# A change to a kernel

A Trainium2 kernel in Tile. Each change is traced through the code before it is run; then its result is given, and at the end why.

## The inputs

From the reference program:

~~~python
kernel_name = 'mk_gnn_ffn_d4_gnn_r32_64c004'
~~~

The reference program's inputs, by name, type and shape:

~~~text
x: float32 [3125, 256]
src: int32 [50000]
dst: int32 [50000]
edge_attr_4: float32 [50000, 4]
edge_attr_8: float32 [50000, 8]
L0_gnn_W: float32 [256, 256]
L0_gnn_a: float32 [512]
L0_ffn_router_w: float32 [32, 256]
L0_ffn_router_b: float32 [32]
L0_ffn_W1: float32 [32, 256, 64]
L0_ffn_b1: float32 [32, 64]
L0_ffn_W2: float32 [32, 64, 256]
L0_ffn_b2: float32 [32, 256]
L1_gnn_w1_s: float32 [64, 64]
L1_gnn_w1_v: float32 [64, 64]
L1_gnn_wsc_s: float32 [64, 64]
L1_gnn_wsc_v: float32 [64, 64]
L1_gnn_w2_s: float32 [128, 64]
L1_gnn_w2_v: float32 [128, 64]
L1_gnn_fc_w1: float32 [8, 64]
L1_gnn_fc_w2: float32 [64, 64]
L1_gnn_fc_w3: float32 [64, 256]
L1_gnn_g_s: float32 [64]
L1_gnn_g_v: float32 [64]
L1_ffn_router_w1: float32 [256, 128]
L1_ffn_router_b1: float32 [128]
L1_ffn_router_w2: float32 [128, 6]
L1_ffn_router_b2: float32 [6]
L1_ffn_expert_w1: float32 [6, 256, 256]
L1_ffn_expert_b1: float32 [6, 256]
L1_ffn_expert_w2: float32 [6, 256, 256]
L1_ffn_expert_b2: float32 [6, 256]
L1_ffn_expert_w3: float32 [6, 256, 256]
L1_ffn_expert_b3: float32 [6, 256]
L2_gnn_Wq: float32 [256, 256]
L2_gnn_bq: float32 [256]
L2_gnn_Wk: float32 [256, 256]
L2_gnn_bk: float32 [256]
L2_gnn_Wv: float32 [256, 256]
L2_gnn_bv: float32 [256]
L2_gnn_Wo: float32 [256, 256]
L2_gnn_bo: float32 [256]
L2_gnn_W1: float32 [256, 512]
L2_gnn_b1: float32 [512]
L2_gnn_W2: float32 [512, 256]
L2_gnn_b2: float32 [256]
L2_gnn_g1: float32 [256]
L2_gnn_be1: float32 [256]
L2_gnn_g2: float32 [256]
L2_gnn_be2: float32 [256]
L2_ffn_Wr: float32 [256, 8]
L2_ffn_br: float32 [8]
L2_ffn_W1: float32 [8, 256, 256]
L2_ffn_b1: float32 [8, 256]
L2_ffn_g1: float32 [8, 256]
L2_ffn_be1: float32 [8, 256]
L2_ffn_m1: float32 [8, 256]
L2_ffn_v1: float32 [8, 256]
L2_ffn_W2: float32 [8, 256, 256]
L2_ffn_b2: float32 [8, 256]
L2_ffn_g2: float32 [8, 256]
L2_ffn_be2: float32 [8, 256]
L2_ffn_m2: float32 [8, 256]
L2_ffn_v2: float32 [8, 256]
L2_ffn_Wo: float32 [8, 256, 256]
L2_ffn_bo: float32 [8, 256]
L3_gnn_W: float32 [4, 256, 64]
L3_gnn_att: float32 [4, 128]
L3_ffn_router_w: float32 [8, 256]
L3_ffn_w1: float32 [8, 256, 256]
L3_ffn_b1: float32 [8, 256]
L3_ffn_w2: float32 [8, 256, 256]
L3_ffn_b2: float32 [8, 256]
~~~

## The kernel

This version passes the check below. Parts that the changes do not touch are left out, as marked.

~~~python
import math
from contextlib import ExitStack
import numpy as np
import concourse.bass as bass
import concourse.tile as tile
from concourse import mybir
from concourse.masks import make_identity
F32 = mybir.dt.float32
BF16 = mybir.dt.bfloat16
I32 = mybir.dt.int32
U32 = mybir.dt.uint32
AF = mybir.ActivationFunctionType
OP = mybir.AluOpType
# ... lines 14 to 16 left out
P = 128
N = 3125
NT = 25
NP = NT * P
D = 256
E = 50000
ET = 392
# ... lines 24 to 29 left out
NH = 4
HD = 64
# ... lines 32 to 34 left out
class Net:
# ... lines 36 to 38 left out
    def pool(self, ctx, name, bufs=1, space=None):
        kw = {} if space is None else {"space": space}
        return ctx.enter_context(self.tc.tile_pool(name=name, bufs=bufs, **kw))
    def load(self, dst, src):
        self.nc.sync.dma_start(out=dst, in_=src)
    def rows(self, ap, n):
        return bass.AP(tensor=ap.tensor, offset=ap.offset, ap=[[0, P], [1, n]])
    def evac(self, dst, src):
        self.flip ^= 1
        if self.flip:
            self.nc.vector.tensor_copy(dst, src)
        else:
            self.nc.scalar.copy(dst, src)
# ... lines 52 to 58 left out
        mv = pool.tile([P, NT, 2], F32, name=f"mv_{key}")
# ... lines 60 to 67 left out
    def normalize(self, dst, src, st, t):
        mv, rstd = st
# ... lines 70 to 72 left out
    def transpose_rows(self, psum, dst, src, t, tag="tp"):
# ... lines 74 to 91 left out
        for t0 in range(0, NT, 4):
# ... lines 93 to 153 left out
            py = psum.tile([P, D], F32, name="py", bufs=2)
# ... lines 155 to 159 left out
            ph = psum.tile([P, 512], F32, name="ph", bufs=3)
# ... lines 161 to 170 left out
            py = psum.tile([P, D], F32, name="py", bufs=2)
# ... lines 172 to 176 left out
    def start(self, ctx):
# ... lines 178 to 198 left out
        self.before = const.tile([P, P], F32, name="before")
        nc.vector.tensor_scalar(self.before, before_i, 0.0, None, op0=OP.is_lt)
        dram = self.pool(ctx, "dram", 1, DRAM)
        self.count = dram.tile([ATT_DRAM + P, 1], F32, name="count")
        self.bias = dram.tile([NP, NP], F32, name="bias")
        self.ytab = dram.tile([NP, D], F32, name="ytab")
# ... lines 205 to 277 left out
    def gnn0(self, ctx):
# ... lines 279 to 287 left out
        with ExitStack() as c:
            tp = self.pool(c, "g0t")
            work = self.pool(c, "g0tw", 2)
            xT, _ = self.ln_T(c, tp, "g0")
            psum = self.pool(c, "g0tp", 2, PSUM)
            for t in range(NT):
                ph = psum.tile([P, D], F32, name="ph")
# ... lines 295 to 308 left out
        psum = self.pool(ctx, "g0p", 1, PSUM)
# ... lines 310 to 341 left out
    def ffn0(self, ctx):
# ... lines 343 to 366 left out
        xT, _ = self.ln_T(ctx, pool, "f0")
# ... lines 368 to 391 left out
        work = self.pool(ctx, "f0w", 1)
        psum = self.pool(ctx, "f0p", 1, PSUM)
# ... lines 394 to 399 left out
                ph = psum.tile([P, 512], F32, name="ph", bufs=3)
# ... lines 401 to 510 left out
        work = self.pool(c, "msw", 2)
        psum = self.pool(c, "msp", 1, PSUM)
# ... lines 513 to 603 left out
    def ffn1(self, ctx):
# ... lines 605 to 622 left out
        xT, _ = self.ln_T(ctx, pool, "f1")
        with ExitStack() as c:
# ... lines 625 to 628 left out
                ph = psum.tile([P, 512], F32, name="ph")
# ... lines 630 to 639 left out
            ww = tp.tile([P, NT, 2], F32, name="ww")
# ... lines 641 to 648 left out
        work = self.pool(ctx, "f1w", 2)
        psum = self.pool(ctx, "f1p", 2, PSUM)
# ... lines 651 to 670 left out
        nc.scalar.activation(s, s, AF.Exp, bias=b0, accum_out=den)
# ... lines 672 to 684 left out
        nc.vector.tensor_scalar(dst, pa, den, None, op0=OP.mult)
# ... lines 686 to 698 left out
    def gnn2(self, ctx):
# ... lines 700 to 715 left out
        with ExitStack() as c:
# ... lines 717 to 720 left out
            with ExitStack() as c2:
# ... lines 722 to 741 left out
                for b0, wd in BLOCKS:
                    hT = work.tile([P, 2, 512], F32, name="hT", bufs=2)
                    for t in range(b0 // P, (b0 + wd) // P):
                        o = t * P - b0
                        hn = work.tile([P, D], F32, name="hn")
# ... lines 747 to 759 left out
                            ph = psum.tile([P, 512], F32, name="ph")
# ... lines 761 to 770 left out
            for i in range(NT):
                bt = self.load_bias(work, i)
                hn = work.tile([P, NH, HD], F32, name="hn")
# ... lines 774 to 814 left out
        work = self.pool(ctx, "g2fw", 2)
        psum = self.pool(ctx, "g2fp", 2, PSUM)
# ... lines 817 to 822 left out
        for b0, wd in BLOCKS:
            hT = work.tile([P, 2, 512], F32, name="hT")
            ts = range(b0 // P, (b0 + wd) // P)
            for t in ts:
                o = t * P - b0
                hn = work.tile([P, D], F32, name="hn", bufs=3)
# ... lines 829 to 839 left out
                ph = psum.tile([P, 512], F32, name="ph")
# ... lines 841 to 847 left out
                py = psum.tile([P, D], F32, name="py")
# ... lines 849 to 851 left out
    def ffn2(self, ctx):
# ... lines 853 to 860 left out
        for b, g, be, m, v in (("b1", "g1", "be1", "m1", "v1"), ("b2", "g2", "be2", "m2", "v2")):
            shift, scale, be, m, v = col(b), col(g), col(be), col(m), col(v)
# ... lines 863 to 875 left out
        xT, _ = self.ln_T(ctx, pool, "f2")
# ... lines 877 to 883 left out
        work = self.pool(ctx, "f2w", 2)
        psum = self.pool(ctx, "f2p", 2, PSUM)
# ... lines 886 to 900 left out
    def gnn3(self, ctx):
# ... lines 902 to 906 left out
        with ExitStack() as c:
# ... lines 908 to 912 left out
            at = tp.tile([P, 2, NH, HD], F32, name="at")
# ... lines 914 to 919 left out
            xT, _ = self.ln_T(c, tp, "g3")
# ... lines 921 to 939 left out
        work = self.pool(ctx, "g3w", 2)
        psum = self.pool(ctx, "g3p", 1, PSUM)
# ... lines 942 to 965 left out
    def ffn3(self, ctx):
# ... lines 967 to 977 left out
        with ExitStack() as c:
# ... lines 979 to 989 left out
            ww = tp.tile([P, NT, 2], F32, name="ww")
# ... lines 991 to 998 left out
        work = self.pool(ctx, "f3w", 2)
        psum = self.pool(ctx, "f3p", 2, PSUM)
# ... lines 1001 to 1027 left out
NB = 25
BN = 125
# ... lines 1030 to 1038 left out
XG = 5
ECH = 391
STAGES = ((98, 0, 3), (196, 3, 6), (270, 6, 9), (330, 9, 11), (370, 11, 13), (ECH, 13, CAP))
FILL = 14
PS = (slice(0, 112), slice(112, BN))
# ... lines 1044 to 1046 left out
SYNC = mybir.DependencyInfo(mybir.DependencyClass.Sync, mybir.DependencyReason.DATA)
class Fast:
# ... lines 1049 to 1052 left out
    def pool(self, ctx, name, bufs=1, space=None):
        kw = {} if space is None else {"space": space}
        return ctx.enter_context(self.tc.tile_pool(name=name, bufs=bufs, **kw))
    def load(self, dst, src):
        self.nc.sync.dma_start(out=dst, in_=src)
# ... lines 1058 to 1060 left out
    def rows(self, ap, n, off=0):
        return bass.AP(tensor=ap.tensor, offset=ap.offset + off, ap=[[0, P], [1, n]])
    def evac(self, dst, src):
        self.flip ^= 1
        if self.flip:
            self.nc.vector.tensor_copy(dst, src)
        else:
            self.nc.scalar.copy(dst, src)
# ... lines 1069 to 1203 left out
    def meta_rows(self, meta, pool):
# ... lines 1205 to 1207 left out
        for n in ("src", "dst"):
            i = pool.tile([P, ET], I32, name=f"{n}i")
            self.load(i, self.a[n])
            f.append(pool.tile([P, ET], F32, name=f"{n}f"))
# ... lines 1212 to 1221 left out
    def places(self, work, psum, k0, k1):
        nc = self.nc
        for c0 in range(k0, k1, 19):
# ... lines 1225 to 1229 left out
            pp = psum.tile([P, 19, 26], F32, name="ps", bufs=2)[:, :n, :]
# ... lines 1231 to 1234 left out
            ps = work.tile([P, 19], F32, name="pps", bufs=2)[:, :n]
            nc.vector.tensor_reduce(ps, pf, AX.X, OP.add)
            nc.vector.tensor_copy(self.pos[:, c0 : c0 + n], ps)
    def hrows(self, tp, work, psum, srow):
# ... lines 1239 to 1243 left out
        rs = self.rsqrt_v(tp, v, "h")
        mr = tp.tile([P, NB], F32, name="hmr")
# ... lines 1246 to 1253 left out
            pw = psum.tile([P, 258], F32, name="ph", bufs=2)
# ... lines 1255 to 1258 left out
            pa = psum.tile([P, 258], F32, name="ph", bufs=2)
# ... lines 1260 to 1275 left out
            ph = psum.tile([P, 258], F32, name="ph", bufs=2)
# ... lines 1277 to 1284 left out
        pt = psum.tile([P, 258], F32, name="ph", bufs=2)
# ... lines 1286 to 1335 left out
    def gnn0(self, ctx):
# ... lines 1337 to 1353 left out
        work = self.pool(ctx, "g0w", 2)
# ... lines 1355 to 1358 left out
        def bucket(i, b):
            _, s0, s1 = STAGES[i]
# ... lines 1361 to 1363 left out
            ld = nc.sync.dma_start(
                out=rd[:, :n, :], in_=self.list[r0 : r0 + n * P, :HEAD].rearrange("(p c) f -> p c f", c=n))
            tc.declare_no_dep(ld.ins, group=f"late{i}", reason="rows behind these slots")
            for st in before[i]:
                tc.add_manual_dep(ld.ins, st, SYNC, reason="the rows of these slots")
# ... lines 1369 to 1384 left out
            pa = bp.tile([P, 258], F32, name="ps", bufs=deep["pa"])
# ... lines 1386 to 1408 left out
        before, sent = {}, []
        def loads(g):
            e0 = g * 8 * P
            at = win.tile([16, 4 * P], F32, name="at", bufs=2)
# ... lines 1413 to 1430 left out
            nc.tensor.matmul(p1, self.w1, S.pop(("at", g)), start=True, stop=True)
# ... lines 1432 to 1447 left out
        def send(g, c0):
# ... lines 1449 to 1458 left out
                ph = wpsum.tile([P, 258], F32, name="ph", bufs=2)
# ... lines 1460 to 1465 left out
            for c in range(2):
                nc.scalar.activation(wv[:, c, 1::2, :], pv[:, c, 1::2, :], AF.Copy,
                                     scale=self.meta[:, k0 + 4 * c, 2:3])
# ... lines 1469 to 1491 left out
        todo, live, routes = [], [], []
        npad = self.pad.shape[1]
        self.places(win, wpsum, 0, 16)
        rows = self.hrows(pool, win, wpsum, srow)
        for i in range(NW + 3):
# ... lines 1497 to 1505 left out
            for c0 in range(4):
# ... lines 1507 to 1514 left out
                if len(todo) + len(live):
                    live = self.advance(todo, live, 1 if c0 < 3 or len(todo) > 25 else 0)
# ... lines 1517 to 1520 left out
        while live:
            live = self.advance(todo, live, 0)
# ... lines 1523 to 1526 left out
        while todo or live or routes:
            live = self.advance(todo, live, 1)
            if routes and next(routes[0], self) is self:
                routes.pop(0)
    def advance(self, todo, live, n):
        live = live + [todo.pop(0) for _ in range(min(n, len(todo)))]
        return [t for t in live if next(t, self) is not self]
# ... lines 1534 to 1541 left out
        for _ in range(3):
# ... lines 1543 to 1551 left out
        nc.vector.tensor_scalar(dst, dst, big, None, op0=OP.add)
        nc.vector.tensor_scalar(dst, dst, big, None, op0=OP.subtract)
# ... lines 1554 to 1563 left out
    def norm_rows(self, work, t0, key):
        nc = self.nc
        mv = work.tile([P, XG, 2], F32, name=f"{key}mv", bufs=2)
# ... lines 1567 to 1573 left out
    def put_rows(self, table, t0, rows):
        self.nc.sync.dma_start(out=table[t0 * P : (t0 + XG) * P].rearrange("(t p) f -> p t f", p=P), in_=rows)
# ... lines 1576 to 1594 left out
    def route0(self, work, psum, t0):
        nc, tc = self.nc, self.tc
        mv, rs = self.norm_rows(work, t0, "r0")
# ... lines 1598 to 1600 left out
        mr = work.tile([P, XG], F32, name="mr0", bufs=2)
        nc.vector.scalar_tensor_tensor(mr, mv[:, :, 0], -1.0, rs, op0=OP.mult, op1=OP.mult)
        pl = psum.tile([P, XG, 32], F32, name="pa", bufs=1)
        for k in range(XG):
            xk = xn[:, k, :]
            nc.scalar.activation(xk, self.x[t0 + k], AF.Identity, bias=mr[:, k : k + 1], scale=rs[:, k : k + 1])
# ... lines 1607 to 1610 left out
            nc.scalar.copy(xT, pt)
# ... lines 1612 to 1615 left out
        self.put_rows(self.xt0, t0, xn)
# ... lines 1617 to 1639 left out
        for k in range(XG):
# ... lines 1641 to 1643 left out
            tc.declare_no_dep(st.ins, group="ids0", reason="other rows")
            tc.add_to_no_dep_group("ids0", st.ins)
            self.last0.append(st.ins.name)
    def ffn0(self, ctx):
# ... lines 1648 to 1650 left out
        psum = self.pool(ctx, "f0p", 2, PSUM)
        work = self.pool(ctx, "f0w", 3)
        ytab = self.dram.tile([T0 * P, D], F32, name="y0")
# ... lines 1654 to 1659 left out
        nc.vector.tensor_tensor(tst, tend, nt, OP.subtract)
        nc.vector.tensor_scalar(tst, tst, float(P), None, op0=OP.mult)
        idt = pool.tile([T0, P], F32, name="idt")
        ld = nc.gpsimd.indirect_dma_start(
            out=idt, out_offset=None, in_=self.ids0.rearrange("(r p) o -> r (p o)", p=P),
            in_offset=bass.IndirectOffsetOnAxis(ap=lx, axis=0))
        for n in self.last0[-24:]:
            tc.add_manual_dep(ld.ins, n, SYNC, reason="the nodes' rows")
# ... lines 1668 to 1678 left out
        for k in range(3):
            h = pool.tile([65, P], F32, name=f"hT{k}")
            nc.vector.memset(h[64:65], 1.0)
            hT.append(h)
        for i in range(T0):
# ... lines 1684 to 1696 left out
            ph = psum.tile([64, P], F32, name="ph", bufs=2)
# ... lines 1698 to 1700 left out
            nc.scalar.activation(h[:64], ph, AF.Relu, bias=w[:64, 384:385])
            py = psum.tile([P, D], F32, name="py", bufs=2)
# ... lines 1703 to 1705 left out
            nc.scalar.dma_start(out=ytab[i * P : (i + 1) * P, :], in_=y)
        live = []
        for t in range(NB):
            g = work.tile([P, D], F32, name="g", bufs=6)
            nc.gpsimd.indirect_dma_start(
                out=g[:BN], out_offset=None, in_=ytab,
                in_offset=bass.IndirectOffsetOnAxis(ap=yi[:BN, t : t + 1], axis=0))
            nc.vector.tensor_tensor(self.x[t][:BN], self.x[t][:BN], g[:BN], OP.add)
            if t % XG == XG - 1 and STOP > 1:
                live.append(self.pre1(work, psum, t - XG + 1))
            live = self.advance([], live, 0)
        while live:
            live = self.advance([], live, 0)
    def start1(self, pool):
# ... lines 1720 to 1723 left out
        for i, (ws, wv) in enumerate((("L1_gnn_w1_s", "L1_gnn_w1_v"), ("L1_gnn_wsc_s", "L1_gnn_wsc_v"))):
# ... lines 1725 to 1739 left out
    def pre1(self, work, psum, t0):
        nc = self.nc
        mv, rs = self.norm_rows(work, t0, "p1")
        yield
        yt = work.tile([P, XG, D], F32, name="yt", bufs=2)
        for k in range(XG):
            x = self.x[t0 + k]
            xn = work.tile([P, D], F32, name="xn1", bufs=3)
            m, r = mv[:, k, 0:1], rs[:, k : k + 1]
            nc.vector.tensor_scalar(xn[:, :64], x[:, :64], m, r, op0=OP.subtract, op1=OP.mult)
            nc.vector.tensor_scalar(
                xn[:, 64:].rearrange("p (d u) -> p d u", d=3), x[:, 64:].rearrange("p (u d) -> p d u", d=3),
                m, r, op0=OP.subtract, op1=OP.mult)
# ... lines 1753 to 1757 left out
            po = psum.tile([P, 2, 2, P], F32, name="py", bufs=2)
            for j in range(2):
                nc.tensor.matmul(po[:, j], xT[:, j, :], self.blk[:, j], start=True, stop=True)
            nc.scalar.copy(yt[:, k, :].rearrange("p (j f) -> p j f", j=2), po[:, :, 0, :])
            nc.scalar.copy(self.sc[:, t0 + k, :].rearrange("p (j f) -> p j f", j=2), po[:, :, 1, :])
            yield
        self.put_rows(self.y1, t0, yt)
# ... lines 1765 to 1770 left out
    def gnn1(self, ctx):
        nc, a, tc = self.nc, self.a, self.tc
        PARTS = ((0, 6), (6, 12), (12, CAP))
        work = self.pool(ctx, "g1w", 2)
        psum = self.pool(ctx, "g1p", 2, PSUM)
        pool = self.pool(ctx, "g1q")
        msg = []
        for k in range(2):
            m = pool.tile([P, 6, 514], F32, name=f"msg{k}")
            nc.gpsimd.memset(m[:, :, 512:], 1.0)
            msg.append(m)
# ... lines 1782 to 1805 left out
        def products(b, part):
# ... lines 1807 to 1814 left out
            mv = m[:, :n, :512].rearrange("p c (j k u) -> p c j k u", j=2, k=4)
            nc.vector.tensor_tensor(mv[:, :, :, 0, :], w[:, :, 0, :, :],
                                    y[:, :, 0:1, :].to_broadcast([P, n, 2, 64]), OP.mult)
            for j in range(2):
                nc.vector.tensor_tensor(mv[:, :, j, 1:, :], y[:, :, 1:, :],
# ... lines 1820 to 1823 left out
            for c in range(n):
                for d in range(3):
                    nc.scalar.activation(s[:, c, d, :], s[:, c, 3, :], AF.Copy,
                                         scale=rd[:, c, 3 + d : 4 + d])
# ... lines 1828 to 1843 left out
        def mid(b):
# ... lines 1845 to 1848 left out
            nc.scalar.copy(m[:BN, 0, :64], pa[:BN, :64])
            nc.scalar.copy(m[:BN, 1:, 64:], pa[:BN, 64:256].rearrange("p (d u) -> p d u", d=3))
            nc.scalar.copy(m[:BN, 1:, :64], pb[:BN, :, 0, :])
            nc.scalar.copy(m[:BN, 0, 64:], pb[:BN, 0, 1, :])
# ... lines 1853 to 1857 left out
        def post(g):
# ... lines 1859 to 1862 left out
            for k in range(XG):
# ... lines 1864 to 1869 left out
                nc.scalar.copy(mT[:, :, :BN], pt[:, :, :BN])
# ... lines 1871 to 1875 left out
                for i, (lo, hi) in enumerate(((0, 64), (64, 256))):
                    junk = work.tile([P, 192], F32, name="junk")
                    nc.scalar.activation(junk[:BN, : hi - lo], o[:BN, k, lo:hi], AF.Square,
                                         scale=(hi - lo) ** -0.5, accum_out=ms[:BN, k, i : i + 1])
# ... lines 1880 to 1896 left out
            routes.append(self.route1(work, psum, g * XG))
        todo, live = [], []
# ... lines 1899 to 1903 left out
        for i, (b, part) in enumerate(steps):
# ... lines 1905 to 1910 left out
            if part[1] == CAP:
                mid(b)
                if b % XG == XG - 1:
                    todo.append(post(b // XG))
            live = self.advance(todo, live, 1)
# ... lines 1916 to 1918 left out
        while todo or live or routes or splits:
            live = self.advance(todo, live, 1)
# ... lines 1921 to 1924 left out
    GS = 256
    NG1 = 2 * N // GS + NE1
    EG = -(-N // GS)
    def route1_start(self, pool, work):
# ... lines 1929 to 1944 left out
        rows = n * self.EG + 1
# ... lines 1946 to 1952 left out
        self.last1 = []
        self.pack1 = self.dram.tile([n, P, 12 * D], F32, name="pack1")
    def split_experts(self, work, pack, names, n):
        nc, a = self.nc, self.a
        for e in range(n):
            for k, name in enumerate(names):
# ... lines 1959 to 1965 left out
    def route1(self, work, psum, t0):
        nc, tc = self.nc, self.tc
        n = self.NE1
        mv, rs = self.norm_rows(work, t0, "q1")
        yield
        xn = work.tile([P, XG, D], F32, name="xnq", bufs=1)
        for k in range(XG):
            xk = xn[:, k, :]
            nc.vector.tensor_scalar(xk, self.x[t0 + k], mv[:, k, 0:1], rs[:, k : k + 1],
                                    op0=OP.subtract, op1=OP.mult)
# ... lines 1976 to 1979 left out
            nc.scalar.copy(xT, pt[:, :2, :])
# ... lines 1981 to 1984 left out
            nc.scalar.activation(rT, pt[:, 2, :], AF.Relu, bias=self.rb1)
# ... lines 1986 to 1988 left out
        self.put_rows(self.xt1, t0, xn)
# ... lines 1990 to 2016 left out
        for k in range(XG):
            for i in range(2):
# ... lines 2019 to 2021 left out
                tc.declare_no_dep(st.ins, group="ids1", reason="other rows")
                tc.add_to_no_dep_group("ids1", st.ins)
                self.last1.append(st.ins.name)
            yield
    def tiles_of(self, pool, psum, cnt, n, size, most, rows, spare=None):
# ... lines 2027 to 2042 left out
        nc.vector.tensor_tensor(li, im, fi, OP.subtract)
        nc.vector.scalar_tensor_tensor(li, ei, float(rows), li, op0=OP.mult, op1=OP.add)
# ... lines 2045 to 2057 left out
    def ffn1(self, ctx):
# ... lines 2059 to 2061 left out
        psum = self.pool(ctx, "f1p", 2, PSUM)
        work = self.pool(ctx, "f1w", 3)
        ytab = self.dram.tile([2 * NB * P + NG1 * GS, D], F32, name="y1e")
# ... lines 2065 to 2068 left out
        eint, lx, _, _ = self.tiles_of(pool, psum, cnt, n, GS, NG1, self.EG, n * self.EG)
        idt = pool.tile([NG1, GS], F32, name="idt")
        ld = nc.gpsimd.indirect_dma_start(
            out=idt, out_offset=None, in_=self.ids1.rearrange("(r p) o -> r (p o)", p=GS),
            in_offset=bass.IndirectOffsetOnAxis(ap=lx, axis=0))
        for s in self.last1[-24:]:
            tc.add_manual_dep(ld.ins, s, SYNC, reason="the rows' places")
# ... lines 2076 to 2090 left out
        for i in range(NG1):
            for _ in range(3 if i > 2 else 0):
# ... lines 2093 to 2114 left out
            nc.scalar.copy(hr[:, 0], pt)
            nc.vector.tensor_tensor(hr[:, 1], pt, hr[:, 0], OP.subtract)
            for l in range(2):
                h = work.tile([P, 2, GS], F32, name="h", bufs=2)
                for m in range(2):
                    ph = psum.tile([P, GS], F32, name="ph", bufs=3)
# ... lines 2121 to 2126 left out
                    nc.scalar.activation(h[:, m, :], ph, AF.Relu, bias=bb[:, l, m : m + 1])
                hr = work.tile([P, 2, 2, GS], F32R, name=f"hr{l}", bufs=2)
                nc.scalar.copy(hr[:, 0], h)
                nc.vector.tensor_tensor(hr[:, 1], h, hr[:, 0], OP.subtract)
            y = work.tile([P, 2, D], F32, name="y")
            for j in range(2):
                py = psum.tile([P, D], F32, name="py", bufs=2)
# ... lines 2134 to 2140 left out
                st = nc.gpsimd.indirect_dma_start(
                    out=ytab, out_offset=bass.IndirectOffsetOnAxis(ap=si[:, j, i : i + 1], axis=0),
                    in_=y[:, j, :], in_offset=None)
                tc.declare_no_dep(st.ins, group="y1e", reason="other rows")
                tc.add_to_no_dep_group("y1e", st.ins)
                self.last1.append(st.ins.name)
            if i == 1:
# ... lines 2148 to 2154 left out
                nc.vector.tensor_tensor(p6, lg[:BN, :, :n], bc, OP.subtract)
                nc.scalar.activation(p6, p6, AF.Exp)
                nc.vector.tensor_reduce(m[:BN], p6, AX.X, OP.add)
                nc.vector.reciprocal(m[:BN], m[:BN])
                nc.vector.tensor_tensor(p6, p6, bc, OP.mult)
                sp = pool.tile([P, NB, 2, n], F32, name="sp")
                nc.vector.tensor_tensor(sp[:BN], pr[:BN, :, None, :n].to_broadcast([BN, NB, 2, n]),
                                        self.oh1[:BN], OP.mult)
                pp = pool.tile([P, NB, 2], F32, name="pp")
                nc.vector.tensor_reduce(pp[:BN], sp[:BN], AX.X, OP.add)
                ww = pool.tile([P, NB, 2], F32, name="ww")
                nc.vector.tensor_tensor(ww[:BN, :, 1], pp[:BN, :, 1], pp[:BN, :, 0], OP.subtract)
                nc.scalar.activation(ww[:BN, :, 1], ww[:BN, :, 1], AF.Exp)
# ... lines 2168 to 2187 stand in the diff
        K = self.KEYS
        cnt = work.tile([P, 54], F32, name="ocnt", bufs=1)
        nc.vector.memset(cnt, 0.0)
        nc.vector.tensor_copy(cnt[:, 1 : NW + 1], self.cnt)
        shift = work.tile([P, 4, P], F32, name="oshift", bufs=1)
        pd = psum.tile([P, NT], F32, name="pc", bufs=1)
        for i, (s, w) in enumerate(((32, 0), (-32, 1), (96, -1), (-96, 2))):
            nc.vector.tensor_scalar(shift[:, i, :], self.dif, float(-s), None, op0=OP.is_equal)
            nc.tensor.matmul(pd, shift[:, i, :], cnt[:, 1 + w : 1 + w + 2 * NT : 2], start=i == 0, stop=i == 3)
        vid = work.tile([P, NT], F32, name="ovid", bufs=1)
        nc.gpsimd.iota(vid, pattern=[[P, NT]], base=0, channel_multiplier=1, allow_small_or_imprecise_dtypes=True)
        row = work.tile([P, NT, 4], F32, name="orow", bufs=1)
# ... lines 2200 to 2217 left out
        nc.vector.tensor_tensor(cum, cum, tot, OP.subtract)
# ... lines 2219 to 2228 left out
        ph = psum.tile([P, K], F32, name="pc", bufs=1)
# ... lines 2230 to 2234 left out
        nc.vector.tensor_tensor(first, first, hist, OP.subtract)
# ... lines 2236 to 2239 left out
        for t0 in range(0, NT, 3):
            n = min(3, NT - t0)
            pr = psum.tile([P, 3, K], F32, name="py", bufs=2)
# ... lines 2243 to 2256 left out
        for t in range(NT):
# ... lines 2258 to 2260 left out
            tc.declare_no_dep(st.ins, group="ordt", reason="other rows")
            tc.add_to_no_dep_group("ordt", st.ins)
            last.append(st.ins.name)
# ... lines 2264 to 2294 left out
        ld = nc.sync.dma_start(out=self.ord, in_=ordt.rearrange("(t p) f -> p t f", p=P))
        for s in last[-24:]:
            tc.add_manual_dep(ld.ins, s, SYNC, reason="the order")
# ... lines 2298 to 2314 left out
    def order_start(self, pool):
# ... lines 2316 to 2320 left out
        self.xq = self.dram.tile([NB * P, 3 * D], F32, name="xq")
        self.kv = self.dram.tile([NB * P, 2 * D], F32, name="kv")
# ... lines 2323 to 2327 left out
    def bias_rows(self, work, dst, row, name, bufs):
# ... lines 2329 to 2331 left out
        for k in range(2):
            self.nc.sync.dma_start(out=dst[k : k + 1, :].bitcast(F32), in_=hl[:, k, :].bitcast(F32))
    def start2(self, pool, work, psum):
# ... lines 2335 to 2337 left out
        for i, n in enumerate("qkv"):
# ... lines 2339 to 2343 left out
        for i, n in enumerate(("g1", "be1")):
# ... lines 2345 to 2347 left out
            pb = psum.tile([P, D], F32, name="py", bufs=2)
# ... lines 2349 to 2351 left out
        nc.vector.tensor_scalar(row[:, :D], row[:, :D], 0.125, None, op0=OP.mult)
        yield
        for k in range(2):
            nc.vector.tensor_scalar(W[:, k], W[:, k], gb[:, 0, k : k + 1], None, op0=OP.mult)
        nc.vector.tensor_scalar(W[:, :, 0, :], W[:, :, 0, :], 0.125, None, op0=OP.mult)
        yield
        self.wqkv = pool.tile([P, 2, 2, 3, D], F32R, name="wqkv")
        self.split(self.wqkv[:, 0], self.wqkv[:, 1], W)
        self.bqkv = pool.tile([2, 3 * D], F32R, name="bqkv")
        self.bias_rows(work, self.bqkv, row, "bhl", 1)
        self.ones2 = pool.tile([2, P], F32R, name="ones2")
        nc.vector.memset(self.ones2.bitcast(F32), 1.0)
# ... lines 2364 to 2388 stand in the diff
                nc.tensor.transpose(pt[:, j, :P], hn[:, j * P : (j + 1) * P], self.ident)
# ... lines 2390 to 2396 stand in the diff
                    for j in range(2):
# ... lines 2398 to 2407 stand in the diff
    def start3(self):
        self.xs = self.dram.tile([NT * P, D], F32, name="xs")
        self.zt = self.dram.tile([NB * P, D + NH], F32, name="zt")
        self.where, self.chunk_tiles = {}, []
        first = 0
        for c, n in enumerate(self.SIZES):
            self.chunk_tiles.append(self.ORDER[first : first + n])
            for k in range(n):
                self.where[self.ORDER[first + k]] = c, k
            first += n
    def chunk_rows(self, table, c):
        first = sum(self.SIZES[:c])
# ... lines 2420 to 2422 left out
    def parts(self, hl, src):
        self.nc.scalar.copy(hl[:, 0], src)
        self.nc.vector.tensor_tensor(hl[:, 1], src, hl[:, 0], OP.subtract)
# ... lines 2426 to 2433 left out
    def norm_chunk(self, work, x, n):
        nc = self.nc
        mv = work.tile([P, self.CT, 2], F32, name="namv", bufs=1)
        for k in range(n):
            st = work.tile([P, 6], F32, name="bnst", bufs=4)
            nc.vector.bn_stats(st, x[:, k, :])
            nc.vector.bn_aggr(mv[:, k, :], st)
        v = work.tile([P, self.CT], F32, name="nav", bufs=1)
        nc.vector.tensor_scalar(v[:, :n], mv[:, :n, 1], EPS, None, op0=OP.add)
        return mv, self.rsqrt_v(work, v[:, :n], "na")
# ... lines 2444 to 2448 left out
    def norm_T(self, work, psum, x, mv, rs, k, hT):
        nc = self.nc
        hn = work.tile([P, D], F32, name="hn", bufs=2)
        nc.vector.tensor_scalar(hn, x[:, k, :], mv[:, k, 0:1], rs[:, k : k + 1], op0=OP.subtract, op1=OP.mult)
        pt = psum.tile([P, 2, P], F32, name="py", bufs=2)
        for j in range(2):
            nc.tensor.transpose(pt[:, j, :], hn[:, j * P : (j + 1) * P], self.ident)
        self.parts(hT[:, :, :, k * P : (k + 1) * P], pt)
        return hn
# ... lines 2458 to 2460 left out
            ph = psum.tile([P, 2 * P], F32, name="ph", bufs=3)
# ... lines 2462 to 2485 left out
    def weights(self, work, pack, e, l, name="we"):
# ... lines 2487 to 2489 left out
    def gnn2(self, ctx):
        nc, a, tc = self.nc, self.a, self.tc
        pool = self.pool(ctx, "g2")
        work = self.pool(ctx, "g2w", 2)
        psum = self.pool(ctx, "g2p", 2, PSUM)
# ... lines 2495 to 2503 left out
        for i, n in enumerate(("g2", "be2")):
            self.load(gb[:, i, :], a[f"L2_gnn_{n}"].rearrange("(k p) -> p k", p=P))
        self.load(b1, a["L2_gnn_b1"])
        pb = psum.tile([P, 2, P], F32, name="py", bufs=2)
# ... lines 2508 to 2536 left out
        def gathers(i):
            t, s0, s1 = steps[i]
            if s0 == 0:
                xg = work.tile([P, 3 * D], F32, name="xg", bufs=5)
                nc.gpsimd.indirect_dma_start(
                    out=xg, out_offset=None, in_=self.xq,
# ... lines 2543 to 2545 left out
            for s in range(s0, s1):
                nc.gpsimd.indirect_dma_start(
                    out=g[:, s - s0, :], out_offset=None, in_=self.kv,
# ... lines 2549 to 2588 left out
        def finish(t):
# ... lines 2590 to 2596 left out
            at = work.tile([P, D], F32, name="at", bufs=2)
            nc.vector.tensor_tensor(at.rearrange("p (h f) -> p h f", h=NH), pa.rearrange("p (h f) -> p h f", h=NH),
# ... lines 2599 to 2601 left out
            for j in range(2):
                nc.tensor.transpose(pt[:, j, :], at[:, j * P : (j + 1) * P], self.ident)
# ... lines 2604 to 2612 left out
            if k == self.SIZES[c] - 1:
                chunks.append(chunk(c))
        def chunk(c):
            xc, hh = XC.pop(c), HH.pop(c)
            n = self.SIZES[c]
            mv, rs = self.norm_chunk(work, hh, n)
            yield
            hT = self.xT_tile(work, n)
            for k in range(n):
                self.norm_T(work, psum, hh, mv, rs, k, hT)
# ... lines 2623 to 2626 left out
            for i in range(2):
                for t0 in pairs:
                    fs[t0, i] = self.hidden(
                        work, psum, lambda z, k, m: w[m // 2][:, z, k, m % 2 * P : (m % 2 + 1) * P], hT, t0, 2 * i,
                        lambda o, p, m: nc.scalar.activation(o, p, AF.Relu, bias=b1[:, m : m + 1]))
# ... lines 2632 to 2634 left out
                py = psum.tile([P, D], F32, name="py", bufs=2)
# ... lines 2636 to 2646 left out
    def softmax_slots(self, work, S, t, lg, mk):
# ... lines 2648 to 2653 left out
        nc.vector.tensor_tensor(lg, lg, m[:, None, :].to_broadcast([P, c, NH]), OP.subtract)
# ... lines 2655 to 2660 left out
    def edge_loop(self, ring, S, gathers, scores, soft, values, finish, chunks):
        steps = self.steps()
        live, pend, part = [], [], 0
        def value():
# ... lines 2665 to 2668 left out
            t, _, s1 = steps[j]
            if s1 == CAPS[t]:
                live.append(finish(t))
        def advance(n):
            live[:] = self.advance([], live, 0)
            for _ in range(n):
                if chunks and next(chunks[0], self) is self:
                    chunks.pop(0)
        for i in range(ring):
            gathers(i)
        left = {c: sum(-(-CAPS[t] // 4) for t in ts) for c, ts in enumerate(self.chunk_tiles)}
        for t in self.ORDER:
            n = -(-CAPS[t] // 4)
            c = self.where[t][0]
            for i in range(n):
                while ("g", part + i) not in S:
                    value()
                scores(part + i)
                for _ in range(4):
                    if pend:
                        value()
                advance(-(-self.chunk_steps // max(left[c] - 2, 1)))
                left[c] -= 1
            while pend:
# ... lines 2693 to 2696 left out
        while pend or live or chunks:
            if pend:
                value()
            advance(1)
    def start_f2(self, pool, work):
# ... lines 2702 to 2708 left out
        for b, g, be, m, v in (("b1", "g1", "be1", "m1", "v1"), ("b2", "g2", "be2", "m2", "v2")):
            shift, scale, be, m, v = col(b), col(g), col(be), col(m), col(v)
            nc.vector.tensor_scalar(v, v, BN_EPS, None, op0=OP.add)
            r = self.rsqrt_v(pool, v, f"f2{b}")
            nc.vector.tensor_tensor(scale, scale, r, OP.mult)
            nc.vector.tensor_tensor(shift, shift, m, OP.subtract)
            nc.vector.tensor_tensor(shift, shift, scale, OP.mult)
            nc.vector.tensor_tensor(shift, shift, be, OP.add)
            norm.append((scale, shift))
# ... lines 2718 to 2722 left out
        def f2(psum, xc, n):
            mv, rs = self.norm_chunk(work, xc, n)
            yield
            xT = self.xT_tile(work, n)
            for k in range(n):
                self.norm_T(work, psum, xc, mv, rs, k, xT)
# ... lines 2729 to 2734 left out
            def bn(l):
                sc, sf = norm[l]
                return lambda e: lambda o, i, m: nc.scalar.activation(
                    o, i, AF.Relu, bias=sf[:, 2 * e + m : 2 * e + m + 1], scale=sc[:, 2 * e + m : 2 * e + m + 1])
# ... lines 2739 to 2744 left out
        py = psum.tile([P, D], F32, name="py", bufs=2)
# ... lines 2746 to 2756 left out
        pl = psum.tile([P, n, 8], F32, name="py", bufs=2)
# ... lines 2758 to 2762 left out
    def softmax_chunk(self, work, lg, n):
# ... lines 2764 to 2767 left out
        nc.vector.tensor_tensor(lg, lg, bc, OP.subtract)
# ... lines 2769 to 2772 left out
    def bias_mix(self, work, psum, xc, cw, b, n):
        nc = self.nc
        for k in range(n):
            pt = psum.tile([P, 2, P], F32, name="py", bufs=2)
            nc.tensor.transpose(pt[:8, 0, :], cw[:, k, :], self.ident)
            wT = work.tile([8, P], F32, name="wT", bufs=2)
            nc.scalar.copy(wT, pt[:8, 0, :])
            py = psum.tile([P, D], F32, name="py", bufs=2)
# ... lines 2781 to 2783 left out
    def start_z(self, pool, work, psum):
        nc, a = self.nc, self.a
        W = pool.tile([P, 2, D + 2 * NH], F32, name="zW")
        at = work.tile([P, 2, NH, HD], F32, name="prod", bufs=3)
        for k in range(2):
            self.load(W[:, k, :D].rearrange("p (h f) -> p h f", h=NH),
                      a["L3_gnn_W"].rearrange("h (k p) f -> k p h f", p=P)[k])
            self.load(at[:, k], bass.AP(tensor=a["L3_gnn_att"].tensor, offset=a["L3_gnn_att"].offset + k * HD,
                                        ap=[[0, P], [2 * HD, NH], [1, HD]]))
        for i in range(2):
            pr = work.tile([P, 2, NH, HD], F32, name="prod", bufs=3)
            nc.vector.tensor_tensor(pr, W[:, :, :D].rearrange("p k (h f) -> p k h f", h=NH),
                                    at[:, i : i + 1].to_broadcast([P, 2, NH, HD]), OP.mult)
            nc.vector.tensor_reduce(W[:, :, D + i * NH : D + (i + 1) * NH], pr, AX.X, OP.add)
        def z3(psum, xc, c):
            n = self.SIZES[c]
            mv, rs = self.norm_chunk(work, xc, n)
            yield
            for k, t in enumerate(self.chunk_tiles[c]):
                hn = work.tile([P, D], F32, name="hn", bufs=2)
                nc.vector.tensor_scalar(hn, xc[:, k, :], mv[:, k, 0:1], rs[:, k : k + 1],
                                        op0=OP.subtract, op1=OP.mult)
                pt = psum.tile([P, 2, P], F32, name="py", bufs=2)
                for j in range(2):
                    nc.tensor.transpose(pt[:, j, :], hn[:, j * P : (j + 1) * P], self.ident)
                hT = work.tile([P, 2, P], F32, name="hT", bufs=2)
                nc.scalar.copy(hT, pt)
                ph = psum.tile([P, D + 2 * NH], F32, name="ph", bufs=3)
# ... lines 2812 to 2814 left out
                nc.scalar.copy(zr, ph[:, : D + NH])
# ... lines 2816 to 2819 left out
                self.tc.declare_no_dep(st.ins, group="zt", reason="other rows")
                self.tc.add_to_no_dep_group("zt", st.ins)
                self.lastz.append(st.ins.name)
                yield
        return z3
    def gnn3(self, ctx):
        nc, a, tc = self.nc, self.a, self.tc
        pool = self.pool(ctx, "g3")
        work = self.pool(ctx, "g3w", 2)
        psum = self.pool(ctx, "g3p", 2, PSUM)
# ... lines 2830 to 2833 left out
        def gathers(i):
            t, s0, s1 = steps[i]
            g = work.tile([P, 4, D + NH], F32, name="zg", bufs=12)
            for s in range(s0, s1):
                ld = nc.gpsimd.indirect_dma_start(
                    out=g[:, s - s0, :], out_offset=None, in_=self.zt,
                    in_offset=bass.IndirectOffsetOnAxis(ap=self.srow[:, OFFS[t] + s : OFFS[t] + s + 1], axis=0))
                if i == 0 and s == 0:
                    for n in self.lastz[-24:]:
                        tc.add_manual_dep(ld.ins, n, SYNC, reason="the rows")
# ... lines 2844 to 2874 left out
        def finish(t):
# ... lines 2876 to 2881 left out
            at = work.tile([P, D], F32, name="at", bufs=2)
            nc.vector.tensor_tensor(at.rearrange("p (h f) -> p h f", h=NH), pa.rearrange("p (h f) -> p h f", h=NH),
                                    r[:, :, None].to_broadcast([P, NH, HD]), OP.mult)
            yield
            nc.gpsimd.tensor_tensor(XC[c][:, k, :], XC[c][:, k, :], at, OP.add)
            if k == self.SIZES[c] - 1:
                chunks.append(chunk(c))
        def chunk(c):
# ... lines 2890 to 2892 left out
            for k, t in enumerate(self.chunk_tiles[c]):
# ... lines 2894 to 2897 left out
                tc.declare_no_dep(st.ins, group="out", reason="other rows")
                tc.add_to_no_dep_group("out", st.ins)
                yield
        self.edge_loop(12, S, gathers, scores, soft, values, finish, chunks)
    def start_f3(self, pool, work):
# ... lines 2903 to 2909 left out
        def f3(psum, xc, n):
            mv, rs = self.norm_chunk(work, xc, n)
            yield
            xT = self.xT_tile(work, n)
            for k in range(n):
                hn = self.norm_T(work, psum, xc, mv, rs, k, xT)
                nc.gpsimd.tensor_tensor(xc[:, k, :], xc[:, k, :], hn, OP.add)
# ... lines 2917 to 2932 left out
            ww = work.tile([P, n, 2], F32, name="ww", bufs=1)
            nc.vector.tensor_tensor(ww, m8[:, :, :2], r[:, :, None].to_broadcast([P, n, 2]), OP.mult)
# ... lines 2935 to 2937 left out
            nc.vector.tensor_tensor(sel, sel, ww[:, :, :, None].to_broadcast([P, n, 2, ne]), OP.mult)
# ... lines 2939 to 2942 left out
            def gelu(e):
                return lambda o, i, m: nc.scalar.activation(o, i, AF.Gelu, bias=b1[:, 2 * e + m : 2 * e + m + 1])
            yield from self.experts(work, psum, xT, xc, cw, n, ne, self.pack3, [gelu])
        return f3
class Slow(Net):
# ... lines 2948 to 2951 left out
    def start(self, ctx, key):
# ... lines 2953 to 2956 left out
        self.before = const.tile([P, P], F32, name="before")
        nc.vector.tensor_scalar(self.before, self.F.dif, 0.0, None, op0=OP.is_lt)
        dram = self.pool(ctx, f"{key}dram", 1, DRAM)
        self.count = dram.tile([ATT_DRAM + P, 1], F32, name="count")
        self.bias = dram.tile([NP, NP], F32, name="bias")
        self.ytab = dram.tile([NP, D], F32, name="ytab")
        self.acc = [dram.tile([NP + P, D + 1], F32, name=f"acc{k}") for k in range(2)]
        self.hmid = dram.tile([NP, D], F32, name="hmid")
    def pieces(self, t):
        v, end = t * P, min(N, (t + 1) * P)
        while v < end:
# ... lines 2968 to 3120 left out
    rows = np.where(v < N, v + v // BN * (P - BN), (v - N) // 3 * BN + v - N + BN)
# ... lines 3122 to 3142 left out
~~~

## The check

Each version is built for the chip and then run in the instruction-level simulator with its race detector on. The run must end, and the outputs must be finite and agree with the reference within bounds. A version can fail by a data race, a semaphore race, a deadlock, NaN or inf, wrong values, a read of memory that it has not written, or a refusal by the build. The simulator fills memory that was never written with NaN and refuses most reads of bytes that still belong to an earlier tile. Tile gives a tile its slot at its first write; tiles of one tag take their slots in the order in which the code first writes them, while other ready work may be reordered; a deadlock over slots is found when the kernel is built.

## Change 1, to the kernel above

~~~diff
--- before.py
+++ after.py
@@ -2168,20 +2168,21 @@
                 nc.vector.tensor_scalar(ww[:BN, :, 0], ww[:BN, :, 1], 1.0, None, op0=OP.add)
                 nc.vector.reciprocal(ww[:BN, :, 0], ww[:BN, :, 0])
                 nc.vector.tensor_tensor(ww[:BN, :, 1], ww[:BN, :, 1], ww[:BN, :, 0], OP.mult)
-        for t0 in range(0, NB, XG):
-            g = work.tile([P, XG, 2, D], F32, name="g", bufs=1)
-            rows = ytab[2 * t0 * P : 2 * (t0 + XG) * P].rearrange("(t p k) f -> p t k f", p=P, k=2)
-            for ps in PS:
-                ld = nc.sync.dma_start(out=g[ps], in_=rows[ps])
-                for s in self.last1[-24:]:
-                    tc.add_manual_dep(ld.ins, s, SYNC, reason="the results")
-            for k in range(XG):
-                for i in range(2):
-                    x = self.x[t0 + k][:BN]
-                    nc.vector.scalar_tensor_tensor(x, g[:BN, k, i, :], ww[:BN, t0 + k, i : i + 1], x,
-                                                   op0=OP.mult, op1=OP.add)
-            for _ in self.pre2(work, psum, t0):
-                pass
+        live = []
+        for t in range(NB):
+            g = work.tile([P, 2, D], F32, name="g", bufs=4)
+            rows = ytab[2 * t * P : 2 * (t + 1) * P].rearrange("(p k) f -> p k f", k=2)
+            ld = nc.sync.dma_start(out=g, in_=rows)
+            for s in self.last1[-24:]:
+                tc.add_manual_dep(ld.ins, s, SYNC, reason="the results")
+            x = self.x[t][:BN]
+            for i in range(2):
+                nc.vector.scalar_tensor_tensor(x, g[:BN, i, :], ww[:BN, t, i : i + 1], x, op0=OP.mult, op1=OP.add)
+            if t % XG == XG - 1:
+                live.append(self.pre2(work, psum, t - XG + 1))
+            live = self.advance([], live, 0)
+        while live:
+            live = self.advance([], live, 0)
     KEYS = 66
     def order(self, work, psum):
         nc, a, tc = self.nc, self.a, self.tc
@@ -2364,25 +2365,30 @@
     def pre2(self, work, psum, t0):
         nc = self.nc
         mv, rs = self.norm_rows(work, t0, "p2")
-        xq = work.tile([P, XG, 3 * D], F32, name="xqt", bufs=1)
-        kv = work.tile([P, XG, 2 * D], F32, name="kvt", bufs=1)
+        mr = work.tile([P, XG], F32, name="p2mr", bufs=2)
+        nc.vector.scalar_tensor_tensor(mr, mv[:, :, 0], -1.0, rs, op0=OP.mult, op1=OP.mult)
         mv2 = work.tile([P, XG, 2], F32, name="p2mv2", bufs=2)
+        yield
+        rows = []
         for k in range(XG):
-            h = xq[:, k, D : 2 * D]
-            nc.gpsimd.tensor_copy(xq[:, k, :D], self.x[t0 + k])
-            nc.vector.tensor_scalar(h, self.x[t0 + k], mv[:, k, 0:1], rs[:, k : k + 1],
-                                    op0=OP.subtract, op1=OP.mult)
+            xq = work.tile([P, 3 * D], F32, name="xqt", bufs=XG + 2)
+            rows.append(xq)
+            h = xq[:, D : 2 * D]
+            nc.gpsimd.tensor_copy(xq[:, :D], self.x[t0 + k])
+            nc.scalar.activation(h, self.x[t0 + k], AF.Identity, bias=mr[:, k : k + 1], scale=rs[:, k : k + 1])
             st = work.tile([P, 6], F32, name="bnst", bufs=4)
             nc.vector.bn_stats(st, h)
             nc.vector.bn_aggr(mv2[:, k, :], st)
-        yield
+            yield
         v = work.tile([P, XG], F32, name="p2v2", bufs=2)
         nc.vector.tensor_scalar(v, mv2[:, :, 1], EPS, None, op0=OP.add)
         rs2 = self.rsqrt_v(work, v, "p2b")
         yield
         for k in range(XG):
+            xq = rows[k]
+            kv = work.tile([P, 2 * D], F32, name="kvt", bufs=3)
             hn = work.tile([P, D], F32, name="hn2", bufs=2)
-            nc.vector.tensor_scalar(hn, xq[:, k, D : 2 * D], mv2[:, k, 0:1], rs2[:, k : k + 1],
+            nc.vector.tensor_scalar(hn, xq[:, D : 2 * D], mv2[:, k, 0:1], rs2[:, k : k + 1],
                                     op0=OP.subtract, op1=OP.mult)
             pt = psum.tile([P, 2, 256], F32, name="pt", bufs=2)
             for j in range(2):
@@ -2390,7 +2396,7 @@
             hT = work.tile([P, 2, 2, P], F32R, name="hT2", bufs=2)
             nc.scalar.copy(hT[:, 0], pt[:, :, :P])
             nc.vector.tensor_tensor(hT[:, 1], pt[:, :, :P], hT[:, 0], OP.subtract)
-            for i, dst in enumerate((xq[:, k, 2 * D :], kv[:, k, :D], kv[:, k, D:])):
+            for i, dst in enumerate((xq[:, 2 * D :], kv[:, :D], kv[:, D:])):
                 ph = psum.tile([P, D], F32, name="ph", bufs=3)
                 q = 0
                 for z, w in ((0, 0), (1, 0), (0, 1)):
@@ -2398,10 +2404,14 @@
                         nc.tensor.matmul(ph, hT[:, z, j, :], self.wqkv[:, w, j, i, :], start=q == 0, stop=False)
                         q += 1
                 nc.tensor.matmul(ph, self.ones2, self.bqkv[:, i * D : (i + 1) * D], start=False, stop=True)
-                self.evac(dst, ph)
+                if i == 1:
+                    nc.vector.tensor_copy(dst, ph)
+                else:
+                    nc.scalar.copy(dst, ph)
+            at = slice((t0 + k) * P, (t0 + k + 1) * P)
+            self.load(self.kv[at], kv)
+            self.load(self.xq[at], xq)
             yield
-        self.put_rows(self.kv, t0, kv)
-        self.put_rows(self.xq, t0, xq)
     ORDER = tuple(range(NT - 1, -1, -1))
     SIZES = (3, 4, 4, 4, 4, 4, 2)
     CT = 4
~~~

### Trace

1. Hunks in order.
 - ffn1 tail: tag `g` goes from one `[P, XG, 2, D]` slot to four `[P, 2, D]` slots. The load goes from two `PS` partition slices to the whole tile, now once per t. `pre2` goes from being drained at once to a `live` list stepped by `advance`.
 - pre2 head: new tag `p2mr`; `xqt` becomes seven `[P, 3*D]` slots; `h` is now made on ScalarE; a yield now follows each k.
 - pre2 second loop: `kvt` becomes three `[P, 2*D]` slots; `hn2` reads `rows[k]`.
 - Evacuation: `self.evac` becomes a fixed VectorE/ScalarE choice.
 - Stores: one `kv` and one `xq` store per tile replace the two `put_rows` calls.

2. Space. D = 256, so one row of D F32 is 1024 bytes. Before: g 10240, xqt 15360, kvt 10240, in all 35840. After: g 4*2048 = 8192, xqt 7*3072 = 21504, kvt 3*2048 = 6144, in all 35840. Only `p2mr` is added, 20 bytes in each of two slots before padding. Growth is negligible, so there is no space finding.

3. Slots of `xqt`: can two or three live generators lock each other? One generator's steps are: the statistics, five trips allocating xq, one trip for rs2, five trips that store, then the end. Generator 0 is appended at t=4 and takes step 1 there. It allocates its five xq at t=5..9. At t=10 it does rs2, while generator 1 (started at t=9) takes the sixth slot. At t=11 generator 0 stores k=0 and generator 1 takes the seventh slot. At t=12 generator 1 needs an eighth, which is generator 0's row 0, already stored at t=11. At t=13 and t=14 it needs rows 1 and 2, stored at t=12 and t=13. At t=15 generator 2 needs row 3, stored at t=14; at t=16 it needs row 4, stored at t=15. Every needed release comes from a last reader earlier in the code: `self.load(self.xq[at], xq)`. The last generator starts at t=24 and is drained by `while live:`. No cycle here.

4. Slots of the small tiles. `p2mv2` has two buffers, first written at t=5, 10, 15 for generators 0, 1, 2. The third write at t=15 needs generator 0's last read, which is its k=4 trip, also at t=15. `return [t for t in live if next(t, self) is not self]` steps generator 0 before generator 2, so the read is written first. `p2mr` is written at t=4, 9, 14, and generator 0's last use is at t=9. `rs2` is made at t=10 and last read at t=15; generator 1 makes its own at t=15 after generator 0's step, so even a single buffer would do. `p2v2` is consumed in the step that makes it. `kvt`, `hn2`, `hT2`, `pt` and `ph` are made and consumed within one step. These close.

5. Values of `h`. `mr` is mean * -1 * rs, and the ACTIVATE computes rs*x + mr, which equals (x - mean)*rs. `mr[:, k : k + 1]` and `rs[:, k : k + 1]` are `[P, 1]` operands, which the Trainium skill (ScalarE: Activation LUTs) allows as per-partition bias and scale. `mr` is fully written over `[P, XG]` before the yield. `rows` is a local list, so each generator keeps its own tiles. Only the rounding of the affine differs.

6. Evacuation and stores. Index i=0 writes `xq[:, 2*D:]` and i=2 writes `kv[:, D:]` on ScalarE; i=1 writes `kv[:, :D]` on VectorE. All three read PSUM into SBUF, which both engines may do. With the raw x in columns 0..255 and h in 256..511, xq is complete before its store, and so is kv. Rows `(t0+k)*P` to `(t0+k+1)*P` are the same rows that `put_rows` addressed through `(t p) f -> p t f`. Nothing printed exempts these DRAM writes from dependency tracking, so later gathers of `self.kv` and `self.xq` wait for them.

7. Update of x before normalisation. At t=4 both multiply-adds into `self.x[4][:BN]` are emitted before `pre2(…, 0)` is appended and stepped. At t=24 the same holds with t0=20. `ww[:BN, t, i : i + 1]` is indexed as before with t in place of t0+k. The order is right.

8. The g load, order. `tc.add_manual_dep(ld.ins, s, SYNC, reason="the results")` is kept for each of the 25 loads over `self.last1[-24:]`. The scatters were appended to that list before this loop, so the waits are those of the old loads.

9. The g load, address. `rows = ytab[2 * t * P : 2 * (t + 1) * P].rearrange("(p k) f -> p k f", k=2)` covers 256 table rows, giving shape [128, 2, 256]. Partition p, choice k is table row 256t + 2p + k. The old view `(t p k)` gave the same number. At t=24 the range ends at 6400 = 2*NB*P, within the table. The bounds and mapping agree.

10. The g load, extent. The old load was `dma_start(out=g[ps], in_=rows[ps])` for `PS = (slice(0, 112), slice(112, BN))`, so partitions 0..124 only. The new line is `nc.sync.dma_start(out=g, in_=rows)`, all 128. At t=0 it also reads table rows 250..255; at t=12, rows 3322..3327; at t=24, rows 6394..6399. Who writes those rows?

11. The printed writer of `ytab` is the scatter `out=ytab, out_offset=bass.IndirectOffsetOnAxis(ap=si[:, j, i : i + 1], axis=0)`. Real results are two for each of 3125 nodes, at 125 nodes per block, so rows 256t to 256t+249. The groups' unused places need destinations too. The table is sized `2 * NB * P + NG1 * GS`, whose last NG1*GS rows offer one spare row for every group slot, above 6400. That sizing points unused slots away from rows 250..255. The code that makes `si`, and the four lines after the allocation of `ytab`, are left out, so a clearing of the pads there cannot be excluded. No printed line writes them.

12. Does the NaN spread? The consumer reads `g[:BN, i, :]`, partitions 0..124, so the pad partitions of g reach no arithmetic and the final output would not be spoiled by them. The fault is the DMA's own read: 6 rows in each of 25 blocks, 150 rows of a DRAM tile, with nothing printed having written them. The check lists a read of unwritten memory as a failure by itself, and unwritten memory holds NaN.

13. Weighing. Slot order, PSUM use, values and DRAM order all close on printed lines. The remaining fault is the widened load in step 10. It would occur on every schedule at the first trip, t=0, whatever the ordering. The forecast is a refused read of never-written rows of `ytab`; the doubt lies in the omitted lines that might fill the pads, and in whether a copy whose stray rows are never consumed is stopped.

Verdict before the run: it reads memory that it has not written, or goes out of bounds (chance of passing: 36 in 100).

### Result

The version produced NaN or inf.

~~~text
NonfiniteError: y1e_21522 has 1536 nan elements, 2.34375%
~~~

## Trying a fix

Step 10 found it. In `y1e_21522`, the table behind `ytab`, one load covers 256 rows of 256 elements, 65536 in all. Its 6 pad rows hold 6 * 256 = 1536, exactly 2.34375%. The repair must read only the first `BN` partitions, since only those are consumed.

~~~diff
--- before.py
+++ after.py
@@ -2173,5 +2173,5 @@
             g = work.tile([P, 2, D], F32, name="g", bufs=4)
             rows = ytab[2 * t * P : 2 * (t + 1) * P].rearrange("(p k) f -> p k f", k=2)
-            ld = nc.sync.dma_start(out=g, in_=rows)
+            ld = nc.sync.dma_start(out=g[:BN], in_=rows[:BN])
             for s in self.last1[-24:]:
                 tc.add_manual_dep(ld.ins, s, SYNC, reason="the results")
~~~

The load now reads rows 256t to 256t+249, the same rows that the two `PS` slices covered, and the multiply-adds read only `g[:BN]`. It is still one load per tile, and no tile grows. The remaining risk is a second fault behind the first, in the slots of the interleaved `pre2` generators or in left-out helpers such as `norm_rows`. The printed slot order closes, so a pass is likely. Chance of passing: 86 in 100.

The patched version passed the check.

The patch cures the fault: the stray rows are no longer read, and the run shows no second fault that the check reports. The word "must" above is too strict: giving the pad rows a writer before the loads would also leave no NaN in the source view, though no run shows it. One load per tile and the interleaved `pre2` stay. The two-slice split of `PS` is not restored: by the Trainium skill (DMA: Bandwidth & Descriptors), a 125-partition side lets an SP load use at most 5 engines, against 16 for 112. The patched version was not run on a chip.

## Why change 1 failed

The rule comes from the check: memory never written holds NaN, and the result shows that a DMA's source view is tested even where nobody uses the values. Before the change, the two slices of `PS` kept the load to partitions 0 to 124.

On a chip the stray rows would hold arbitrary bytes in partitions that `g[:BN, i, :]` never reads, so only the checker objects. No chip run shows it.

The trace in hindsight. The cause was right, but the kind of failure was not. Steps 10 to 12 decided it.

Step 13 is false in "a refused read of never-written rows": the read was not refused as unwritten; its NaN fill was reported.

Step 11 rested on left-out lines (`si` and the lines after `ytab`). The result settles its doubt: the pads were not filled. It also settles step 13's doubt whether a copy of unused stray rows is stopped: it is.

Step 6 leaned on unprinted lines for store ordering, and the patched version passes with those stores.

To carry over. When the source view of a DMA is widened, here from slices of a padded DRAM table to whole tiles, check that every element it newly covers has been written before the load, because the simulator tests the source for NaN even if the extra partitions are never consumed.
